# Single-core graph-attention layer with layer norm and residual: four-chunk masked-attention pipeline in split fp32r over five hand-synchronised engines

A Trainium2 kernel in raw Bass, reviewed for correctness before it was run.

## The reference

~~~python
import numpy as np
import jax
import jax.numpy as jnp
def _softmax(x, axis=-1):
    return jax.nn.softmax(x, axis=axis)
def _gelu(x):
    return jax.nn.gelu(x, approximate=True)
def _silu(x):
    return jax.nn.silu(x)
def _sigmoid(x):
    return jax.nn.sigmoid(x)
def _layernorm(x, axis=-1, eps=1e-05):
    m = jnp.mean(x, axis=axis, keepdims=True)
    v = jnp.var(x, axis=axis, keepdims=True)
    return (x - m) / jnp.sqrt(v + eps)
def _scatter_add(tgt, idx, src, axis=0):
    return tgt.at[idx].add(src)
def _segment_sum(src, seg, n):
    return jax.ops.segment_sum(src, seg, n)
kernel_name = 'mk_adj_preln_d1_adj_r2_2b2e38'
def setup_inputs(seed: int=0):
    np.random.seed(seed)
    _w = jnp.asarray
    def _rec_inputs():
        import jax
        import jax.numpy as jnp
        _gk = jax.random.key(seed)
        x = -0.0002928 + 1 * jax.random.normal(jax.random.fold_in(_gk, 1), (4096, 256), jnp.float32)
        _a = jax.random.bernoulli(jax.random.fold_in(_gk, 2), 0.00390625, (4096, 4096))
        adj = _a.astype(jnp.int32)
        return (x, adj)
    x, adj = _rec_inputs()
    def _L0_gnn_setup():
        import jax, jax.numpy as jnp
        import numpy as np
        N = 4096
        IN_F = 256
        OUT_F = 256
        ALPHA = 0.2
        key = jax.random.key(seed)
        k1, k2, k3, k4, k5 = jax.random.split(key, 5)
        inp = jax.random.normal(k1, (N, IN_F), dtype=jnp.float32)
        adj = jax.random.randint(k2, (N, N), 0, 2, dtype=jnp.int32)
        W1 = jax.random.normal(k3, (IN_F, OUT_F), dtype=jnp.float32) * (1.0 / np.sqrt(IN_F))
        b1 = jnp.zeros((OUT_F,), dtype=jnp.float32)
        a = jax.random.normal(k4, (2 * OUT_F,), dtype=jnp.float32) * (1.0 / np.sqrt(2 * OUT_F))
        a1 = a[:OUT_F]
        a2 = a[OUT_F:]
        b2 = jnp.zeros((), dtype=jnp.float32)
        return {'inp': inp, 'adj': adj, 'W1': W1, 'b1': b1, 'a1': a1, 'a2': a2, 'b2': b2}
    _L0_gnn_all = _L0_gnn_setup()
    _L0_gnn_in = {k: v for k, v in _L0_gnn_all.items() if k in ('W1', 'b1', 'a1', 'a2', 'b2')}
    del _L0_gnn_all
    return {'x': x, 'adj': adj, 'L0_gnn_W1': _L0_gnn_in['W1'], 'L0_gnn_b1': _L0_gnn_in['b1'], 'L0_gnn_a1': _L0_gnn_in['a1'], 'L0_gnn_a2': _L0_gnn_in['a2'], 'L0_gnn_b2': _L0_gnn_in['b2']}
def reference(x, adj, L0_gnn_W1, L0_gnn_b1, L0_gnn_a1, L0_gnn_a2, L0_gnn_b2):
    import jax
    import jax.numpy as jnp
    def _L0_gnn_ref(inp, adj, W1, b1, a1, a2, b2):
        import jax, jax.numpy as jnp
        import numpy as np
        N = 4096
        IN_F = 256
        OUT_F = 256
        ALPHA = 0.2
        h = inp @ W1 + b1
        e = jax.nn.leaky_relu((h @ a1)[:, None] + (h @ a2)[None, :] + b2, ALPHA)
        attention = jnp.where(adj > 0, e, jnp.float32(-1000000000000.0))
        attention = jax.nn.softmax(attention, axis=1)
        h_prime = attention @ h
        return jax.nn.elu(h_prime)
    h = jnp.maximum(_layernorm(x, axis=-1), 0.0)
    x = x + _L0_gnn_ref(h, adj, L0_gnn_W1, L0_gnn_b1, L0_gnn_a1, L0_gnn_a2, L0_gnn_b2)
    return x
_drawn_inputs = setup_inputs
def setup_inputs(seed=0):
    import zlib
    import numpy as np
    out = dict(_drawn_inputs(seed))
    spreads = {'L0_gnn_b1': (0.0, 0.1)}
    factors = {}
    for name, (base, spread) in spreads.items():
        noise = np.random.default_rng([zlib.crc32(name.encode()), seed]).standard_normal(out[name].shape)
        drawn = base * np.exp(spread * noise) if base else spread * noise
        out[name] = jnp.asarray(drawn.astype(out[name].dtype))
    for name, factor in factors.items():
        out[name] = (out[name] * factor).astype(out[name].dtype)
    return out
~~~

## The kernel

A first version; none has passed the check yet.

The kernel normalises x, projects it through W1 in fp32 and obtains both attention scores from fp32 matmuls on the same `hnT`. It then forms unnormalised attention weights as max(R_i·q_j, 1), so the row factor exp(0.2·s1) cancels and no row maximum is needed. DVE builds one half of each weight pair and ACT the other, a mask multiplies them by the adjacency, and each weight and each feature is split into an fp32r high and low part, giving three matmuls per block. Eight PSUM banks hold 1024 output rows per chunk. The ELU and residual of one chunk run under the matmuls of the next, with early buffers laid over late ones to fit SBUF.

~~~python
from contextlib import ExitStack
import concourse.bass as bass
from concourse import mybir
P = 128
N = 4096
F = 256
KC = F // P
TILES = N // P
BANKS = 8
CW = BANKS * P
CHUNKS = N // CW
PAIRS = TILES // 2
SLOTS = 4
ROUNDS = PAIRS // SLOTS
GT = 4
GROUPS = TILES // GT
LOADS = 4
LT = TILES // LOADS
HW = F + 2
EPS = 1e-5
SLOPE = 0.2
TOP = 70.0
HALF = 4
FIRST_ROUND, LAST_ROUND = 0, ROUNDS - 1
def pair_no(ic, r, c):
    return ic * PAIRS + r * SLOTS + c
def source(r, c):
    return r * (2 * SLOTS) + 2 * c
def ahead(ic, r, c, k):
    if c + k < SLOTS:
        return ic, r, c + k
    if r is LAST_ROUND:
        return ic + 1, 0, c + k - SLOTS
    return ic, r + 1, c + k - SLOTS
def at_least(n, least):
    return not isinstance(n, int) or n >= least
def build(nc, adj_t, x, W1, b1, a1, a2, b2, out):
    fp32, fp32r, i32 = mybir.dt.float32, mybir.dt.float32r, mybir.dt.int32
    ALU, ACT, AX = mybir.AluOpType, mybir.ActivationFunctionType, mybir.AxisListType
    ds = bass.ds
    x_v = x.rearrange("(t p) f -> p t f", p=P)
    out_v = out.rearrange("(t p) f -> p t f", p=P)
    ctx = ExitStack()
    with ctx:
        def sb(name, shape, dt=fp32):
            return ctx.enter_context(nc.sbuf_tensor(name, shape, dt))
        def over(name, shape, dt, host, skip=0):
            return nc.alloc_sbuf_tensor_at(name, shape, dt, offset=nc.lookup_mloc(host).addr + skip)
        def sem(name):
            return ctx.enter_context(nc.semaphore(name))
        hp_hi = sb("hp_hi", [P, TILES, HW], fp32r)
        hp_lo = sb("hp_lo", [P, TILES, HW], fp32r)
        h_raw = over("h_raw", [P, TILES, HW], fp32, hp_lo)
        S = sb("S", [P, N])
        R = sb("R", [P, N])
        adj_s = sb("adj_s", [P, SLOTS, 2, CW], i32)
        adj_w = adj_s[:, :, :, :].bitcast(fp32)
        t_s = sb("t_s", [P, 2, 2, CW])
        w_hi = sb("w_hi", [P, 2, 2, CW], fp32r)
        w_lo = sb("w_lo", [P, 2, 2, CW], fp32r)
        y = sb("y", [P, BANKS, HW])
        r_s = sb("r_s", [P, HALF, F])
        e_s = sb("e_s", [P, HALF, F])
        o_s = sb("o_s", [P, HALF, F])
        x_lo = over("x_lo", [P, TILES // 2, F], fp32, w_hi)
        x_hi = over("x_hi", [P, TILES // 2, F], fp32, w_lo)
        x_half = [x_lo, x_hi]
        xn = over("xn", [P, 2, GT, F], fp32, t_s)
        hnT = over("hnT", [P, 2, KC, GT * P], fp32, t_s, 2 * GT * F * 4)
        junk = over("junk", [P, 6, F], fp32, y)
        W1x = sb("W1x", [P, KC, F + 1])
        a1rep = sb("a1rep", [P, KC, P])
        b1x = sb("b1x", [P, F + 1])
        ab = sb("ab", [P, 2, F])
        w1a1 = sb("w1a1", [P, KC])
        ident = sb("ident", [P, P])
        ones = sb("ones", [P, P])
        stats = sb("stats", [P, LT, 6])
        mom = sb("mom", [P, 4, LT])
        mean = sb("mean", [P, TILES])
        var = sb("var", [P, TILES])
        std = sb("std", [P, TILES])
        rstd = sb("rstd", [P, TILES])
        eps = sb("eps", [P, 1])
        ba = sb("ba", [P, 3])
        hs = sb("hs", [P, KC, GROUPS])
        hsum = sb("hsum", [P, KC])
        hsrep = sb("hsrep", [P, KC, P])
        h_mean = sb("h_mean", [P, F])
        gm = sb("gm", [P, 8])
        q = sb("q", [P, TILES])
        v = sb("v", [P, TILES])
        d8 = sb("d8", [P, TILES])
        flag = sb("flag", [P, BANKS])
        den = sb("den", [P, BANKS])
        rden = sb("rden", [P, BANKS])
        ps = ctx.enter_context(nc.psum_tensor("ps", [P, BANKS, 512], fp32))
        H0, S0 = 2, 6
        x_in = [sem(f"x_in{c}") for c in range(LOADS)]
        w_in = sem("w_in")
        vec_in = sem("vec_in")
        adj_in = [sem(f"adj_in{s}") for s in range(SLOTS)]
        pool_c = sem("pool_c")
        dve_c = sem("dve_c")
        const_ready = sem("const_ready")
        var_ready = sem("var_ready")
        std_ready = sem("std_ready")
        xn_ready = sem("xn_ready")
        tp_ready = sem("tp_ready")
        hn_ready = sem("hn_ready")
        h_ready = sem("h_ready")
        h_kept = sem("h_kept")
        s_ready = sem("s_ready")
        s_kept = sem("s_kept")
        hsrep_ready = sem("hsrep_ready")
        hmean_ps = sem("hmean_ps")
        hmean_kept = sem("hmean_kept")
        pmax_ready = sem("pmax_ready")
        pmaxT_ready = sem("pmaxT_ready")
        g1_ready = sem("g1_ready")
        g_ps = sem("g_ps")
        g_ready = sem("g_ready")
        qv_ready = sem("qv_ready")
        s2_used = sem("s2_used")
        S_ready = sem("S_ready")
        R_ready = sem("R_ready")
        ones_col = sem("ones_col")
        prep_done = sem("prep_done")
        eps_ready = sem("eps_ready")
        d8_ready = sem("d8_ready")
        hp_tile = sem("hp_tile")
        act_relu = sem("act_relu")
        dve_t = sem("dve_t")
        dve_y = sem("dve_y")
        hp_ready = sem("hp_ready")
        act_t = sem("act_t")
        masked = sem("masked")
        hi_ready = sem("hi_ready")
        lo_ready = sem("lo_ready")
        pe_done = sem("pe_done")
        bank_done = sem("bank_done")
        evacuated = sem("evacuated")
        y_ready = sem("y_ready")
        r_ready = sem("r_ready")
        e_ready = sem("e_ready")
        em_ready = sem("em_ready")
        xo_in = sem("xo_in")
        sum1 = sem("sum1")
        used = sem("used")
        stored = sem("stored")
        block = ctx.enter_context(nc.Block())
        @block.sync
        def _(sp):
            for c in range(LOADS):
                half, off = x_half[c // 2], (c % 2) * LT
                sp.dma_start(half[:, off:off + LT, :], x_v[:, c * LT:(c + 1) * LT, :]).then_inc(x_in[c], 16)
            for s in range(SLOTS):
                sp.dma_start(adj_s[:, s, :, :], adj_t[s, :, :, :]).then_inc(adj_in[s], 16)
            with sp.Fori(1, CHUNKS * ROUNDS) as k:
                for s in range(SLOTS):
                    sp.wait_ge(lo_ready, (k - 1) * SLOTS + s + 1)
                    sp.dma_start(adj_s[:, s, :, :], adj_t[ds(k * SLOTS + s, 1), :, :, :].rearrange("a p s c -> p (a s) c"))\
                        .then_inc(adj_in[s], 16)
        @block.gpsimd
        def _(pool):
            pool.memset(ones[:, :], 1.0).then_inc(pool_c, 1)
            pool.memset(ident[:, :], 0.0).then_inc(pool_c, 1)
            pool.wait_ge(pool_c, 2)
            pool.affine_select(out=ident[:, :], in_=ident[:, :], compare_op=ALU.not_equal, fill=1.0, base=0,
                               pattern=[[-1, P]], channel_multiplier=1).then_inc(pool_c, 1)
            with pool.Fori(0, 2 * CHUNKS) as k:
                pool.wait_ge(stored, k * 16)
                pool.dma_start(o_s[:, :, :], x_v[:, ds(k * HALF, HALF), :]).then_inc(xo_in, 16)
                pool.wait_ge(xo_in, (k + 1) * 16)
                pool.wait_ge(r_ready, k + 1)
                pool.tensor_tensor(o_s[:, :, :], o_s[:, :, :], r_s[:, :, :], ALU.add).then_inc(sum1, 1)
                pool.wait_ge(sum1, k + 1)
                pool.wait_ge(em_ready, k + 1)
                pool.tensor_tensor(o_s[:, :, :], o_s[:, :, :], e_s[:, :, :], ALU.add).then_inc(used, 1)
                pool.wait_ge(used, k + 1)
                pool.dma_start(out_v[:, ds(k * HALF, HALF), :], o_s[:, :, :]).then_inc(stored, 16)
            pool.wait_ge(stored, 2 * CHUNKS * 16)
        @block.scalar
        def _(act):
            act.dma_start(W1x[:, :, 0:F], W1.rearrange("(c p) f -> p c f", p=P)).then_inc(w_in, 16)
            act.dma_start(ab[:, 0, :], a1.partition_broadcast(P)).then_inc(vec_in, 16)
            act.dma_start(ab[:, 1, :], a2.partition_broadcast(P)).then_inc(vec_in, 16)
            act.dma_start(b1x[:, 0:F], b1.partition_broadcast(P)).then_inc(vec_in, 16)
            act.dma_start(ba[:, 2:3], b2.partition_broadcast(P)).then_inc(vec_in, 16)
            def root(c):
                act.wait_ge(var_ready, c + 1)
                act.activation(std[:, c * LT:(c + 1) * LT], var[:, c * LT:(c + 1) * LT], ACT.Sqrt,
                               scale=1.0 / F, bias=eps[:, 0:1]).then_inc(std_ready, 1)
            def relu_T(g):
                u = g % 2
                if g >= 2:
                    act.wait_ge(s_ready, g - 1)
                for kc in range(KC):
                    act.wait_ge(tp_ready, KC * g + kc + 1)
                    act.activation(hnT[:, u, kc, :], ps[:, kc, :], ACT.Relu,
                                   accum_out=hs[:, kc, g:g + 1]).then_inc(hn_ready, 1)
            def keep_s(g):
                act.wait_ge(s_ready, g + 1)
                act.activation(S[:, g * GT * P:(g + 1) * GT * P], ps[:, S0 + g % 2, :], ACT.Copy).then_inc(s_kept, 1)
            act.wait_ge(eps_ready, 1)
            root(0)
            relu_T(0)
            for g in range(GROUPS):
                if g % 2 == 0 and g // 2 + 1 < LOADS:
                    root(g // 2 + 1)
                if g + 1 < GROUPS:
                    relu_T(g + 1)
                keep_s(g)
            act.wait_ge(g_ready, 1)
            act.activation(v[:, :], h_raw[:, :, F], ACT.Exp, scale=SLOPE, bias=gm[:, 5:6]).then_inc(qv_ready, 1)
            act.activation(q[:, :], h_raw[:, :, F], ACT.Exp, scale=1 - SLOPE, bias=gm[:, 4:5]).then_inc(qv_ready, 1)
            def exp_R(ic):
                act.wait_ge(S_ready, ic + 1)
                act.activation(R[:, ds(ic * CW, CW)], S[:, ds(ic * CW, CW)], ACT.Exp).then_inc(R_ready, 1)
            def t_second(ic, r, c):
                n = pair_no(ic, r, c)
                if at_least(n, 2):
                    act.wait_ge(masked, n - 1)
                buf = t_s[:, c % 2, 1, :]
                act.activation(buf, S[:, ds(ic * CW, CW)], ACT.Relu, bias=d8[:, ds(source(r, c) + 1, 1)])\
                    .then_inc(act_relu, 1)
                act.wait_ge(act_relu, n + 1)
                act.activation(buf, buf, ACT.Exp).then_inc(act_t, 1)
            def high(ic, r, c):
                n = pair_no(ic, r, c)
                act.wait_ge(masked, n + 1)
                if at_least(n, 2):
                    act.wait_ge(pe_done, n - 1)
                act.activation(w_hi[:, c % 2, :, :], adj_w[:, c, :, :], ACT.Copy).then_inc(hi_ready, 1)
            def hp_high(r, c):
                for s in range(2):
                    jb = source(r, c) + s
                    act.activation(hp_hi[:, ds(jb, 1), :], h_raw[:, ds(jb, 1), :], ACT.Copy,
                                   scale=v[:, ds(jb, 1)]).then_inc(hp_tile, 1)
            def evacuate(ic):
                if at_least(ic, 1):
                    act.wait_ge(r_ready, 2 * ic)
                for ib in range(BANKS):
                    if ib < BANKS - 1:
                        act.wait_ge(bank_done, ic * (BANKS - 1) + ib + 1)
                    else:
                        act.wait_ge(pe_done, ic * PAIRS + PAIRS)
                    act.activation(y[:, ib, :], ps[:, ib, 0:HW], ACT.Copy).then_inc(evacuated, 1)
            def exp_y(ic, hf, js):
                act.wait_ge(y_ready, ic + 1)
                act.wait_ge(used, ic * 2 + hf)
                for j in js:
                    ib = hf * HALF + j
                    act.activation(e_s[:, j, :].unsqueeze(1), y[:, ds(ib, 1), 0:F], ACT.Exp,
                                   scale=rden[:, ds(ib, 1)]).then_inc(e_ready, 1)
            def round_of(ic, r, first, last):
                for c in range(SLOTS):
                    if first and not (r is LAST_ROUND and c == SLOTS - 1):
                        hp_high(*ahead(ic, r, c, 1)[1:])
                    high(ic, r, c)
                    if r is FIRST_ROUND and c == 0 and not first:
                        evacuate(ic - 1)
                    if not (last and r is LAST_ROUND and c >= SLOTS - 2):
                        t_second(*ahead(ic, r, c, 2))
                    if r is FIRST_ROUND and c == 2 and not last:
                        exp_R(ic + 1)
                    if not first and r is not FIRST_ROUND and r is not LAST_ROUND and c in (1, 2):
                        exp_y(ic - 1, r - 1, (2 * c - 2, 2 * c - 1))
            def chunk(ic, first=False, last=False):
                round_of(ic, FIRST_ROUND, first, last)
                with act.Fori(1, ROUNDS - 1) as r:
                    round_of(ic, r, first, last)
                round_of(ic, LAST_ROUND, first, last)
            exp_R(0)
            act.wait_ge(ones_col, 1)
            hp_high(0, 0)
            act.wait_ge(d8_ready, 1)
            t_second(0, 0, 0)
            t_second(0, 0, 1)
            chunk(0, first=True)
            with act.Fori(1, CHUNKS - 1) as ic:
                chunk(ic)
            chunk(CHUNKS - 1, last=True)
            evacuate(CHUNKS - 1)
            for hf in range(2):
                exp_y(CHUNKS - 1, hf, range(HALF))
        @block.tensor
        def _(pe):
            def transposes(g, u):
                pe.wait_ge(xn_ready, g + 1)
                for kc in range(KC):
                    if at_least(g, 1):
                        pe.wait_ge(hn_ready, (g - 1) * KC + kc + 1)
                    for t in range(GT):
                        last = pe.transpose(ps[:, kc, t * P:(t + 1) * P], xn[:, u, t, kc * P:(kc + 1) * P],
                                            ident[:, :])
                    last.then_inc(tp_ready, 1)
            def project(g, u):
                pe.wait_ge(hn_ready, g * KC + KC)
                if at_least(g, 1):
                    pe.wait_ge(h_kept, g)
                for t in range(GT):
                    for kc in range(KC):
                        last = pe.matmul(ps[:, H0 + t, 0:F + 1], hnT[:, u, kc, t * P:(t + 1) * P], W1x[:, kc, :],
                                         start=kc == 0, stop=kc == KC - 1)
                last.then_inc(h_ready, 1)
                if at_least(g, 2):
                    pe.wait_ge(s_kept, g - 1)
                for kc in range(KC):
                    last = pe.matmul(ps[:, S0 + u, :], a1rep[:, kc, :], hnT[:, u, kc, :],
                                     start=kc == 0, stop=kc == KC - 1)
                last.then_inc(s_ready, 1)
            pe.wait_ge(pool_c, 3)
            transposes(0, 0)
            pe.wait_ge(const_ready, 1)
            transposes(1, 1)
            project(0, 0)
            transposes(2, 0)
            project(1, 1)
            with pe.Fori(1, GROUPS // 2 - 1) as k:
                transposes(2 * k + 1, 1)
                project(2 * k, 0)
                transposes(2 * k + 2, 0)
                project(2 * k + 1, 1)
            transposes(GROUPS - 1, 1)
            project(GROUPS - 2, 0)
            project(GROUPS - 1, 1)
            pe.wait_ge(hsrep_ready, 1)
            for kc in range(KC):
                last = pe.matmul(ps[:, 0, 0:F], hsrep[:, kc, :], W1x[:, kc, 0:F], start=kc == 0, stop=kc == KC - 1)
            last.then_inc(hmean_ps, 1)
            pe.wait_ge(pmax_ready, 1)
            pe.transpose(ps[0:1, 1, 0:P], gm[:, 0:1], ident[:, :]).then_inc(pmaxT_ready, 1)
            pe.wait_ge(g1_ready, 1)
            pe.matmul(ps[:, H0, 0:1], ones[0:1, 0:P], gm[0:1, 1:2], start=True, stop=True).then_inc(g_ps, 1)
            def pair(ic, m, b, first, start=False, stop=False):
                n = ic * PAIRS + m
                pe.wait_ge(lo_ready, n + 1)
                if first:
                    pe.wait_ge(hp_ready, 2 * m + 2)
                for s in range(2):
                    hh = hp_hi[:, ds(2 * m + s, 1), :]
                    hl = hp_lo[:, ds(2 * m + s, 1), :]
                    for ib in range(BANKS):
                        col = slice(ib * P, (ib + 1) * P)
                        acc = ps[:, ib, 0:HW].unsqueeze(1)
                        if start and s == 0 and not first:
                            pe.wait_ge(evacuated, ic * BANKS - BANKS + ib + 1)
                        pe.matmul(acc, w_hi[:, b, s, col], hh, start=start and s == 0, stop=False)
                        pe.matmul(acc, w_hi[:, b, s, col], hl, start=False, stop=False)
                        last = pe.matmul(acc, w_lo[:, b, s, col], hh, start=False, stop=stop and s == 1)
                        if stop and s == 1 and ib < BANKS - 1:
                            last.then_inc(bank_done, 1)
                last.then_inc(pe_done, 1)
            def chunk(ic, first=False):
                pair(ic, 0, 0, first, start=True)
                pair(ic, 1, 1, first)
                with pe.Fori(1, PAIRS // 2 - 1) as k:
                    pair(ic, 2 * k, 0, first)
                    pair(ic, 2 * k + 1, 1, first)
                pair(ic, PAIRS - 2, 0, first)
                pair(ic, PAIRS - 1, 1, first, stop=True)
            pe.wait_ge(prep_done, 1)
            chunk(0, first=True)
            with pe.Fori(1, CHUNKS) as ic:
                chunk(ic)
        @block.vector
        def _(dve):
            links = [0]
            def link(ins):
                links[0] += 1
                ins.then_inc(dve_c, 1)
                dve.wait_ge(dve_c, links[0])
            dve.memset(eps[:, :], EPS).then_inc(eps_ready, 1)
            def moments(c):
                dve.wait_ge(x_in[c], 16)
                half, off = x_half[c // 2], (c % 2) * LT
                for t in range(LT):
                    last = dve.bn_stats(stats[:, t, :], half[:, off + t, :])
                link(last)
                dve.tensor_tensor(mom[:, 0, :], stats[:, :, 1], stats[:, :, 4], ALU.add)
                dve.tensor_tensor(mom[:, 1, :], stats[:, :, 1], stats[:, :, 4], ALU.subtract)
                link(dve.tensor_tensor(mom[:, 2, :], stats[:, :, 2], stats[:, :, 5], ALU.add))
                dve.tensor_scalar(mean[:, c * LT:(c + 1) * LT], mom[:, 0, :], 0.5, None, ALU.mult)
                link(dve.tensor_tensor(mom[:, 3, :], mom[:, 1, :], mom[:, 1, :], ALU.mult))
                dve.scalar_tensor_tensor(var[:, c * LT:(c + 1) * LT], mom[:, 3, :], F / 4.0, mom[:, 2, :],
                                         ALU.mult, ALU.add).then_inc(var_ready, 1)
            def inverse(c):
                dve.wait_ge(std_ready, c + 1)
                link(dve.reciprocal(rstd[:, c * LT:(c + 1) * LT], std[:, c * LT:(c + 1) * LT]))
            def normalise(g):
                if g >= 2:
                    dve.wait_ge(tp_ready, KC * (g - 1))
                half, off = x_half[g // (GROUPS // 2)], (g % (GROUPS // 2)) * GT
                for t in range(GT):
                    tile = g * GT + t
                    last = dve.tensor_scalar(xn[:, g % 2, t, :], half[:, off + t, :], mean[:, tile:tile + 1],
                                             rstd[:, tile:tile + 1], ALU.subtract, ALU.mult)
                last.then_inc(xn_ready, 1)
            def keep_h(g):
                dve.wait_ge(h_ready, g + 1)
                dve.tensor_tensor(h_raw[:, g * GT:(g + 1) * GT, 0:F + 1], ps[:, H0:H0 + GT, 0:F + 1],
                                  b1x[:, :].unsqueeze(1).broadcast_to([P, GT, F + 1]), ALU.add).then_inc(h_kept, 1)
            moments(0)
            inverse(0)
            normalise(0)
            normalise(1)
            dve.wait_ge(w_in, 16)
            dve.wait_ge(vec_in, 64)
            dve.memset(b1x[:, F:F + 1], 0.0)
            for kc in range(KC):
                for a, dst in ((0, w1a1[:, kc:kc + 1]), (1, W1x[:, kc, F:F + 1])):
                    dve.tensor_tensor_reduce(out=junk[:, 2 * kc + a, :], in0=W1x[:, kc, 0:F], in1=ab[:, a, :], scale=1.0, scalar=0.0,
                                             op0=ALU.mult, op1=ALU.add, accum_out=dst)
            dve.wait_ge(pool_c, 3)
            for a in range(2):
                last = dve.tensor_tensor_reduce(out=junk[:, 4 + a, :], in0=b1x[:, 0:F], in1=ab[:, a, :], scale=1.0, scalar=0.0,
                                                op0=ALU.mult, op1=ALU.add, accum_out=ba[:, a:a + 1])
            link(last)
            for kc in range(KC):
                last = dve.tensor_scalar(a1rep[:, kc, :], ones[:, :], w1a1[:, kc:kc + 1], 1 - SLOPE, ALU.mult, ALU.mult)
            last.then_inc(const_ready, 1)
            link(dve.tensor_tensor(gm[:, 6:7], ba[:, 0:1], ba[:, 1:2], ALU.add))
            link(dve.tensor_tensor(gm[:, 7:8], gm[:, 6:7], ba[:, 2:3], ALU.add))
            for c in range(LOADS):
                if c + 1 < LOADS:
                    moments(c + 1)
                    inverse(c + 1)
                    normalise(2 * c + 2)
                keep_h(2 * c)
                if c + 1 < LOADS:
                    normalise(2 * c + 3)
                keep_h(2 * c + 1)
            dve.wait_ge(h_kept, GROUPS)
            dve.reduce_max(gm[:, 0:1], h_raw[:, :, F], AX.X).then_inc(pmax_ready, 1)
            dve.wait_ge(hn_ready, GROUPS * KC)
            link(dve.reduce_sum(hsum[:, :], hs[:, :, :], AX.X))
            for kc in range(KC):
                last = dve.tensor_scalar(hsrep[:, kc, :], ones[:, :], hsum[:, kc:kc + 1], None, ALU.mult)
            last.then_inc(hsrep_ready, 1)
            dve.wait_ge(pmaxT_ready, 1)
            dve.reduce_max(gm[0:1, 1:2], ps[0:1, 1, 0:P], AX.X).then_inc(g1_ready, 1)
            dve.wait_ge(g_ps, 1)
            link(dve.tensor_copy(gm[:, 2:3], ps[:, H0, 0:1]))
            dve.tensor_scalar(gm[:, 4:5], gm[:, 2:3], -(1 - SLOPE), None, ALU.mult)
            dve.tensor_scalar(gm[:, 5:6], gm[:, 2:3], -SLOPE, None, ALU.mult)
            last = dve.tensor_scalar(gm[:, 3:4], gm[:, 2:3], gm[:, 7:8], 1 - SLOPE, ALU.add, ALU.mult)
            last.then_inc(g_ready, 1)
            dve.wait_ge(g_ready, 1)
            dve.tensor_scalar(d8[:, :], h_raw[:, :, F], 1 - SLOPE, gm[:, 4:5], ALU.mult, ALU.add).then_inc(d8_ready, 1)
            def finish_S(ic):
                part = S[:, ds(ic * CW, CW)]
                dve.tensor_scalar(part, part, gm[:, 3:4], TOP, ALU.add, ALU.min).then_inc(S_ready, 1)
            dve.wait_ge(s_kept, GROUPS)
            finish_S(0)
            dve.wait_ge(qv_ready, 2)
            dve.wait_ge(d8_ready, 1)
            dve.memset(h_raw[:, :, F], 1.0)
            dve.memset(h_raw[:, :, F + 1], 0.0).then_inc(ones_col, 1)
            dve.wait_ge(hmean_ps, 1)
            dve.scalar_tensor_tensor(h_mean[:, :], ps[:, 0, 0:F], 1.0 / N, b1x[:, 0:F], ALU.mult, ALU.add)\
                .then_inc(prep_done, 1)
            def hp_low(r, c):
                for s in range(2):
                    jb = source(r, c) + s
                    dve.wait_ge(hp_tile, jb + 1)
                    dve.scalar_tensor_tensor(hp_lo[:, ds(jb, 1), :], h_raw[:, ds(jb, 1), :], v[:, ds(jb, 1)],
                                             hp_hi[:, ds(jb, 1), :].bitcast(fp32), ALU.mult, ALU.subtract)\
                        .then_inc(hp_ready, 1)
            def t_first(ic, r, c):
                n = pair_no(ic, r, c)
                if at_least(n, 2):
                    dve.wait_ge(masked, n - 1)
                dve.tensor_scalar(t_s[:, c % 2, 0, :], R[:, ds(ic * CW, CW)], q[:, ds(source(r, c), 1)], 1.0,
                                  ALU.mult, ALU.max).then_inc(dve_t, 1)
            def mask(ic, r, c):
                n = pair_no(ic, r, c)
                dve.wait_ge(adj_in[c], (ic * ROUNDS + r + 1) * 16)
                dve.wait_ge(dve_t, n + 1)
                dve.wait_ge(act_t, n + 1)
                dve.scalar_tensor_tensor(adj_w[:, c, :, :], adj_s[:, c, :, :], 0.0, t_s[:, c % 2, :, :],
                                         ALU.is_gt, ALU.mult).then_inc(masked, 1)
            def low(ic, r, c):
                n = pair_no(ic, r, c)
                dve.wait_ge(hi_ready, n + 1)
                if at_least(n, 2):
                    dve.wait_ge(pe_done, n - 1)
                dve.tensor_tensor(w_lo[:, c % 2, :, :], adj_w[:, c, :, :], w_hi[:, c % 2, :, :].bitcast(fp32),
                                  ALU.subtract).then_inc(lo_ready, 1)
            def fix_y(ic):
                dve.wait_ge(evacuated, ic * BANKS + BANKS)
                dve.tensor_scalar(flag[:, :], y[:, :, F], 0.0, None, ALU.is_equal).then_inc(dve_y, 1)
                dve.wait_ge(dve_y, 3 * ic + 1)
                dve.tensor_tensor(den[:, :], y[:, :, F], flag[:, :], ALU.add).then_inc(dve_y, 1)
                dve.wait_ge(dve_y, 3 * ic + 2)
                dve.reciprocal(rden[:, :], den[:, :]).then_inc(dve_y, 1)
                dve.wait_ge(dve_y, 3 * ic + 3)
                for ib in range(BANKS):
                    last = dve.scalar_tensor_tensor(y[:, ib, 0:F], h_mean[:, :], flag[:, ib:ib + 1], y[:, ib, 0:F],
                                                    ALU.mult, ALU.add)
                last.then_inc(y_ready, 1)
            def relu_y(ic, hf):
                dve.wait_ge(y_ready, ic + 1)
                dve.wait_ge(used, ic * 2 + hf)
                for j in range(HALF):
                    ib = hf * HALF + j
                    last = dve.tensor_scalar(r_s[:, j, :].unsqueeze(1), y[:, ds(ib, 1), 0:F], rden[:, ds(ib, 1)], 0.0,
                                             ALU.mult, ALU.max)
                last.then_inc(r_ready, 1)
            def expm1_y(ic, hf):
                dve.wait_ge(e_ready, (ic * 2 + hf + 1) * HALF)
                dve.tensor_scalar(e_s[:, :, :], e_s[:, :, :], 1.0, -1.0, ALU.min, ALU.add).then_inc(em_ready, 1)
            def round_of(ic, r, first, last):
                inner = r is not FIRST_ROUND and r is not LAST_ROUND
                for c in range(SLOTS):
                    end = last and r is LAST_ROUND
                    if first and not (r is LAST_ROUND and c == SLOTS - 1):
                        hp_low(*ahead(ic, r, c, 1)[1:])
                    if not (end and c == SLOTS - 1):
                        mask(*ahead(ic, r, c, 1))
                    if not (end and c >= SLOTS - 2):
                        t_first(*ahead(ic, r, c, 2))
                    low(ic, r, c)
                    if r is FIRST_ROUND and c == 1 and not last:
                        finish_S(ic + 1)
                    if r is FIRST_ROUND and c == 2 and not first:
                        fix_y(ic - 1)
                    if inner and c == 1 and not first:
                        relu_y(ic - 1, r - 1)
                    if inner and c == 3 and not first:
                        expm1_y(ic - 1, r - 1)
                    if r is LAST_ROUND and c == 0 and not last:
                        dve.wait_ge(R_ready, ic + 2)
            def chunk(ic, first=False, last=False):
                round_of(ic, FIRST_ROUND, first, last)
                with dve.Fori(1, ROUNDS - 1) as r:
                    round_of(ic, r, first, last)
                round_of(ic, LAST_ROUND, first, last)
            dve.wait_ge(R_ready, 1)
            t_first(0, 0, 0)
            t_first(0, 0, 1)
            hp_low(0, 0)
            mask(0, 0, 0)
            chunk(0, first=True)
            with dve.Fori(1, CHUNKS - 1) as ic:
                chunk(ic)
            chunk(CHUNKS - 1, last=True)
            fix_y(CHUNKS - 1)
            for hf in range(2):
                relu_y(CHUNKS - 1, hf)
                expm1_y(CHUNKS - 1, hf)
def kernel(x, adj, L0_gnn_W1, L0_gnn_b1, L0_gnn_a1, L0_gnn_a2, L0_gnn_b2):
    import numpy as np
    import concourse.bacc as bacc
    from concourse.bass_utils import run_bass_kernel_spmd
    tiles = np.asarray(adj).reshape(CHUNKS, CW, PAIRS, 2, P).transpose(0, 2, 4, 3, 1)
    arrays = {
        "adj_t": np.ascontiguousarray(tiles.reshape(CHUNKS * PAIRS, P, 2, CW)),
        "x": np.ascontiguousarray(x),
        "W1": np.ascontiguousarray(L0_gnn_W1),
        "b1": np.ascontiguousarray(L0_gnn_b1),
        "a1": np.ascontiguousarray(L0_gnn_a1),
        "a2": np.ascontiguousarray(L0_gnn_a2),
        "b2": np.ascontiguousarray(L0_gnn_b2).reshape(1),
    }
    nc = bacc.Bacc("TRN2", target_bir_lowering=False, num_devices=1)
    args = [nc.dram_tensor(name, a.shape, mybir.dt.from_np(a.dtype), kind="ExternalInput").ap()
            for name, a in arrays.items()]
    out = nc.dram_tensor("out", (N, F), mybir.dt.float32, kind="ExternalOutput").ap()
    build(nc, *args, out)
    r = run_bass_kernel_spmd(nc, [arrays], core_ids=[0])
    return r.results[0]["out"]
~~~

## The check

The check is the build for the chip, then a run in the instruction-level simulator with its race detector on. The run must end, and the outputs must be finite and agree with the reference within bounds. The ways it can end:

A. it passes
B. a data race: two accesses to the same memory (SBUF, PSUM or DRAM) that nothing orders, a PSUM bank conflict among them
C. a semaphore race: a wait that different increments can meet, or an increment or clear that is not ordered with a wait and can change what the wait sees
D. deadlock or hang: instructions wait on each other for ever, whether the build finds the cycle, the simulator stops, or the run times out
E. NaN or inf turns up in an output or on the way
F. wrong values: finite, but they differ from the reference by more than the check allows
G. a read of memory that was never written or still holds another tile's data, or an access out of bounds
H. the build refuses the kernel: no space, an operand or instruction that the hardware rules do not allow, or a check of the builder such as low-precision accumulation
I. the chip stops the program with an error

## The review, before the run

**SBUF space.** The named tensors sum to about 211,950 bytes per partition, or about 212,100 with 32-byte padding. The Trainium skill's SBUF page leaves about 208 KiB (212,992), so it fits with under 1 KiB to spare.

The overlays match their hosts: `x_lo`/`x_hi` are 16,384 bytes each, `xn` plus `hnT` are 8,192 + 8,192 in `t_s`, and `junk` is 6,144 inside `y`'s 8,256.

**Overlay lifetimes.**
- `t_s` is first written after ACT's `keep_s(7)` and DVE's `wait_ge(s_kept, GROUPS)`. Both imply the last projection has finished with `hnT` and `xn`.
- `w_hi` is first written behind `masked >= 1`, after every `normalise`.
- `hp_lo` replaces `h_raw` one tile at a time, behind `wait_ge(hp_tile, jb + 1)`, so ACT has read that tile.
- Column F+1 of `h_raw` gets its memset before `ones_col`.

**Prep order.** PE runs T0, T1, P0, T2, P1, then T3 P2 T4 P3, T5 P4 T6 P5, T7 P6 P7.
- Transposes wait `(g - 1) * KC + kc + 1` on `hn_ready`.
- Projections wait `h_kept >= g` and `s_kept >= g - 1`.
- `relu_T` waits `s_ready >= g - 1`, and `normalise` waits `tp_ready >= 2(g-1)`.
- `root(c+1)` needs `moments(c+1)`, which DVE reaches after `keep_h(2c-1)`; ACT needs nothing later. No cycle.

**Weight pipeline, pair n.**
- `mask(n+1)` needs `act_t >= n+2`; ACT issues `t_second(n+1)` after `high(n-1)`.
- `high(n)` and `low(n)` wait `pe_done >= n-1`, so pair n-2 has released the buffer.
- `t_first(n+2)` and `t_second(n+2)` wait `masked >= n+1`, so the shared half of `t_s` is free.
- The adjacency reload waits `lo_ready >= (k-1)*4+s+1`, so both readers of the slot are finished. `adj_in[c]` has one DMA in flight and the wait `(ic*4+r+1)*16` matches.

**PSUM.** `bank_done` rises 7 per chunk, matching `ic * (BANKS - 1) + ib + 1`; bank 7 uses `pe_done >= 16(ic+1)`. The next chunk waits `ic*8-8+ib+1` on `evacuated` before each `start`. Each group owns a bank, so `start` clears no other group's bits.

Chunk 0 waits `prep_done`, which follows the last reads of banks 0–2 and `s_kept = 8`. No bank is touched by two engines at once, which the skill's PSUM page requires.

At the chunk boundary ACT runs `high(16)` before `evacuate(0)`. Pair 15 needs only `low(15)`, already reachable. No cycle.

**Epilogue.**
- `evacuate(ic)` waits `r_ready >= 2*ic`; ACT's own `exp_y` reads are covered through DVE's `e_ready` waits in `expm1_y` and ACT's later `masked` waits.
- `e_ready` rises 8 per chunk against `(ic*2+hf+1)*4`. `dve_y` rises 3 per chunk.
- `r_s` and `e_s` are rewritten only after `used >= ic*2+hf`. Pool needs k = 0..7 and gets 8 of each increment.
- `rden` is rewritten only after both `expm1_y` waits saw ACT's reads finish.

**Same-engine hazards.** The skill's VectorE page says program order alone does not make a read after write safe. Dependent DVE steps use, among others, `link`, `dve_t`, `dve_y` or `y_ready`; ACT's Relu then Exp uses `act_relu`.

**Semaphores.** Each has one incrementing engine or queue. `vec_in` takes four DMAs and is waited only at the total, 64.

**Values.** The adjacency index is pair*256 + s*128 + p, matching `source(r, c) + s`. The variance merge uses F/4 = 64 = 128·128/256, correct if `bn_stats` returns count times variance. Bias terms move into `gm[:, 3:4]` consistently. The clamp at 70 keeps R finite. Empty rows fall back to `h_mean`. The dropped low-by-low product is negligible.

**Least trust.** The builder's acceptance of forms the code relies on: register-held slices used as scalar pointers (`scale=v[:, ds(jb, 1)]`, `bias=d8[:, ds(...)]`), `rearrange("a p s c -> p (a s) c")` merging a size-1 axis, and overlapping `alloc_sbuf_tensor_at`. SBUF is also nearly full. No line shown contradicts these forms.

Chances: A 68%, B 7%, C 3%, D 4%, E 2%, F 5%, G 2%, H 8%, I 1%.

Forecast: A.

## The result

The version passed the check.

## Why

The only evidence is one pass of the finished version. No earlier try and no run with a part left out is shown, so what follows is read from the code, and every slip named is not run.

**Adjacency slots.** `mask` writes fp32 weights over the int32 adjacency in place, `high` reads them, then `low` reads them. `low` waits `hi_ready >= n + 1`, so `lo_ready` stands for both readers. SP reloads only after `sp.wait_ge(lo_ready, (k - 1) * SLOTS + s + 1)`. A wait on `hi_ready` there would let the DMA overwrite a slot while `low` still reads it.

**Weight buffers.** Pair n uses `w_hi[:, c % 2]` and `w_lo[:, c % 2]`. Both writers wait `pe_done >= n - 1`, so pair n-2 has left the buffer. `t_s` is paired the same way through `masked >= n - 1`. One less in `high`'s `pe_done` wait would let it overwrite `w_hi` under PE's reads of pair n-2; `low` is also held back through `hi_ready`.

**Chunk boundary.** On ACT, `high` for pair 16 comes first, then `evacuate(0)`. That evacuation needs pair 15, which needs only `low(15)` and `hi_ready` 16, both already reachable. PE's pair 16 then takes each bank through `evacuated`.

Had `evacuate` stood after `high` for pair 18, ACT would wait there for `pe_done >= 17`. PE would stand in pair 16 waiting for `evacuated`, which ACT raises only later. That is a cycle.

**Bank counts.** `bank_done` rises 7 times per chunk, because bank 7 uses `pe_done`. The wait `ic * (BANKS - 1) + ib + 1` matches. With `BANKS` in its place, `evacuate(1)` at bank 6 would want 15 when 14 exist. The fifteenth comes from the last pair of chunk 2, and PE in chunk 2 waits for bank 6 to be evacuated before reaching it.

**`h_raw` under `hp_lo`.** `hp_low` overwrites each tile in place after `dve.wait_ge(hp_tile, jb + 1)`, so ACT has read the tile. The score column is replaced by ones only after `dve.wait_ge(qv_ready, 2)`, when ACT has formed `q` and `v` from it. Without the second wait, the memset would race with those two reads.

**Epilogue.** `evacuate(ic)` waits `r_ready >= 2 * ic` before overwriting `y`, and ACT's own `exp_y` reads are covered through DVE's `e_ready` waits in `expm1_y` and ACT's later `masked` waits. `relu_y` waits `y_ready` although the same engine wrote `y`. `r_s` and `e_s` are rewritten behind `used >= ic*2 + hf`. Pool gets two `r_ready` and two `em_ready` per chunk, eight of each over its eight trips.

**Numerics.** exp(leaky(z)) equals exp(0.2z)·max(exp(0.8z), 1). The exp(0.2·s1) factor cancels, `v` carries exp(0.2(s2−g)), and `t_first` and `t_second` compute the same max in two ways. The biases missing from both scores return through `gm[:, 7:8]`, scaled with g into `gm[:, 3:4]`. Three of the four split products are kept.

**Not settled.** The error margin is not shown, nor whether the low parts were needed or the clamp at 70 ever acted. The empty-row path was probably never used: a row has no neighbour with chance about e^-16, or about 0.0004 expected rows in 4096.

## On a chip

The pass does not show that a chip rounds the fp32r high and low parts and evaluates Exp and Sqrt as the simulator does, nor that the schedule runs to its end at real engine speeds. That the result depends on these parts rests on the code; nothing shown includes a chip run.

## The review in hindsight

The forecast was right. It rested on following the pair pipeline by index: `mask(n+1)` against `t_second(n+1)`, `pe_done >= n-1` for the double buffer, and the boundary where `high(16)` stands before `evacuate(0)`. The count of 7 `bank_done` per chunk ruled out one possible hang.

The least-trusted place was the builder's acceptance of register-held scalar pointers, the axis-merging `rearrange` and the overlapping allocations. The pass shows that all were accepted, and that about 211,950 bytes fit.

One real gap: under overlay lifetimes it mentions the memset of column F+1 but not the riskier one of column F, which ACT reads to form `v` and `q`. The line that closes it is `dve.wait_ge(qv_ready, 2)`, and it belonged in the list.

## What to carry to other kernels

Where one buffer has several readers and a single semaphore frees it, check that this semaphore comes from the last reader, and that this reader waited for the others; here `lo_ready` does so for the adjacency slots. Where work of one stage is placed inside the next, count out the boundary with real pair numbers, because a position a step or two later can close a cycle. When one member of a group signals through another semaphore, as bank 7 does here, the multiplier in the waits on the group's own semaphore must drop with it.
